# One-hot generation in the node-selection loop: linear selection table with a reciprocal-square-root activation in place of the quadratic form with Relu

A Trainium2 kernel in Tile, reviewed for correctness before it was run.

## The reference

~~~python
import numpy as np
import jax
import jax.numpy as jnp
def _softmax(x, axis=-1):
    return jax.nn.softmax(x, axis=axis)
def _gelu(x):
    return jax.nn.gelu(x, approximate=True)
def _silu(x):
    return jax.nn.silu(x)
def _sigmoid(x):
    return jax.nn.sigmoid(x)
def _layernorm(x, axis=-1, eps=1e-05):
    m = jnp.mean(x, axis=axis, keepdims=True)
    v = jnp.var(x, axis=axis, keepdims=True)
    return (x - m) / jnp.sqrt(v + eps)
def _scatter_add(tgt, idx, src, axis=0):
    return tgt.at[idx].add(src)
def _segment_sum(src, seg, n):
    return jax.ops.segment_sum(src, seg, n)
kernel_name = 'mk_gnn_preln_d1_gnn_r8_0cdbfd'
def setup_inputs(seed: int=0):
    np.random.seed(seed)
    _w = jnp.asarray
    def _rec_inputs():
        import jax
        import jax.numpy as jnp
        _gk = jax.random.key(seed)
        x = -0.0008691 + 1 * jax.random.normal(jax.random.fold_in(_gk, 1), (6250, 128), jnp.float32)
        _s = jax.random.randint(jax.random.fold_in(_gk, 2), (100000,), 0, 6250, jnp.int32)
        _d = jax.random.randint(jax.random.fold_in(_gk, 3), (100000,), 0, 6250, jnp.int32)
        _loop = jnp.arange(6250, dtype=jnp.int32)
        src = jnp.concatenate([_s, _d, _loop])
        dst = jnp.concatenate([_d, _s, _loop])
        _o = jnp.argsort(dst, stable=True)
        src = src[_o]
        dst = dst[_o]
        return (x, src, dst)
    x, src, dst = _rec_inputs()
    def _L0_gnn_setup():
        import jax, jax.numpy as jnp
        import numpy as np
        N_NODES = 1250
        N_EDGES = 80000
        IN_CH = 128
        OUT_CH = 128
        key = jax.random.key(seed)
        k1, k2, k3, k4 = jax.random.split(key, 4)
        x = jax.random.normal(k1, (N_NODES, IN_CH), dtype=jnp.float32)
        edge_index = jax.random.randint(k2, (2, N_EDGES), 0, N_NODES, dtype=jnp.int64)
        bound = 1.0 / np.sqrt(2 * IN_CH)
        W = jax.random.uniform(k3, (OUT_CH, 2 * IN_CH), dtype=jnp.float32, minval=-bound, maxval=bound)
        b = jax.random.uniform(k4, (OUT_CH,), dtype=jnp.float32, minval=-bound, maxval=bound)
        return {'x': x, 'W': W, 'b': b, 'edge_index': edge_index}
    _L0_gnn_all = _L0_gnn_setup()
    _L0_gnn_in = {k: v for k, v in _L0_gnn_all.items() if k in ('W', 'b')}
    del _L0_gnn_all
    return {'x': x, 'src': src, 'dst': dst, 'L0_gnn_W': _L0_gnn_in['W'], 'L0_gnn_b': _L0_gnn_in['b']}
def reference(x, src, dst, L0_gnn_W, L0_gnn_b):
    import jax
    import jax.numpy as jnp
    def _L0_gnn_ref(x, W, b, edge_index):
        import jax, jax.numpy as jnp
        import numpy as np
        N_NODES = 1250
        N_EDGES = 80000
        IN_CH = 128
        OUT_CH = 128
        src, dst = (edge_index[0], edge_index[1])
        x_i = x[dst]
        x_j = x[src]
        feat = jnp.concatenate([x_i, x_j - x_i], axis=-1)
        msg = feat @ W.T + b
        out = jax.ops.segment_max(msg, dst, num_segments=x.shape[0])
        return jnp.where(jnp.isfinite(out), out, 0.0)
    edge_index = jnp.stack([src, dst])
    h = jnp.maximum(_layernorm(x, axis=-1), 0.0)
    x = x + _L0_gnn_ref(h, L0_gnn_W, L0_gnn_b, edge_index)
    return x
_drawn_inputs = setup_inputs
def setup_inputs(seed=0):
    import zlib
    import numpy as np
    out = dict(_drawn_inputs(seed))
    spreads = {}
    factors = {}
    for name, (base, spread) in spreads.items():
        noise = np.random.default_rng([zlib.crc32(name.encode()), seed]).standard_normal(out[name].shape)
        drawn = base * np.exp(spread * noise) if base else spread * noise
        out[name] = jnp.asarray(drawn.astype(out[name].dtype))
    for name, factor in factors.items():
        out[name] = (out[name] * factor).astype(out[name].dtype)
    return out
~~~

## The kernel before

This version passed the check below.

Parts that the change does not touch are left out, as marked.

~~~python
import math
from contextlib import ExitStack
import concourse.bass as bass
import concourse.tile as tile
from concourse import mybir
from concourse.masks import make_identity
F32 = mybir.dt.float32
F32R = mybir.dt.float32r
F16 = mybir.dt.float16
BF16 = mybir.dt.bfloat16
I32 = mybir.dt.int32
I16 = mybir.dt.int16
AF = mybir.ActivationFunctionType
ALU = mybir.AluOpType
PSUM = bass.MemoryType.PSUM
DRAM = bass.MemoryType.DRAM
P = 128
FMAX = float.fromhex("0x1.fffffep+127")
FMAXR = float.fromhex("0x1.ffep+127")
VMAX = 1.0e30
WMAX = 1.0e30
EPS = 1e-5
MAGIC = 12582912.0
L = 125
LD = 49
WIN = 1792
NBLK = WIN // P
HWIN = 1024
SH = 41
NS = 472
ST = 576
OV = 136
GR = 396
MENDK = 64
U = 6
GB = 8
TL = 10
UL = 6
MID = 62
MG = 4
SQ = 64
WN = 14
PB = 12
DB = PB + 13
def divisor_near(n, target, most):
    return min((d for d in range(1, most + 1) if n % d == 0), key=lambda d: abs(d - target))
def gnn_kernel(tc, x, src, dst, W, b, out):
    nc = tc.nc
    N, C = x.shape
    E = src.shape[0]
    Q = N // L
    assert C == P and Q * L == N and Q <= 50 and P * LD >= N and E >= 2 * HWIN and N < 1 << DB - PB
    KROW = 50
    GQ = 10
    NG = GR // U
    assert GR % U == 0 and GR + OV <= ST and NS <= ST and 2 * WIN <= 1 << PB
    STEP = round(E * LD / N)
    LASTD = N - (P - 1) * LD
    PARTS = ((0, 112), (112, L))
    deg = E / N
    near = [min(max(round((P * i + P / 2) / deg - WN / 2), 0), LD - WN) for i in range(NBLK)]
    DPARTS = ((0, 4, 168), (4, 8, 204), (8, 12, 232), (12, 16, 262), (16, 20, 292), (20, 24, 324), (24, 28, 356), (28, 32, 386),
              (32, LD, GR + 1))
    SG = Q - MG
    q_base = Q * L
    V = nc.vector
    G_ = nc.gpsimd
    A_ = nc.scalar
    T_ = nc.tensor
    S_ = nc.sync
    NPAD = P * LD
    def at(ap, offset, pattern):
        return bass.AP(tensor=ap.tensor, offset=ap.offset + offset, ap=pattern)
    def gather(o, table, idx):
        G_.indirect_dma_start(out=o, out_offset=None, in_=table,
                              in_offset=bass.IndirectOffsetOnAxis(ap=idx, axis=0))
    def iota(o, pattern, base, mult):
        G_.iota(o, pattern=pattern, base=base, channel_multiplier=mult, allow_small_or_imprecise_dtypes=True)
    with ExitStack() as ctx:
        const = ctx.enter_context(tc.tile_pool(name="const", bufs=1))
        dram = ctx.enter_context(tc.tile_pool(name="dram", bufs=1, space=DRAM))
        Bt = dram.tile([NPAD, C], F32, name="Bt")
        XA = dram.tile([N, C], F32, name="XA")
        SC = dram.tile([2, 1], I32, name="SC")
        LT = dram.tile([P * ST, 1], I32, name="LT")
        M = dram.tile([P * (GR + 2), C], F32, name="M")
        M_v = M.rearrange("(k p) c -> p k c", p=P)
        bad = const.tile([1, 1], I32, name="bad")
        ident = const.tile([P, P], F32, name="ident")
        wT = const.tile([P, 2 * C], F32, name="wT")
        bb = const.tile([L, C], F32, name="bb")
        eps = const.tile([L, 1], F32, name="eps")
        with ExitStack() as body:
            body.enter_context(tc.manual_schedule())
            keep = body.enter_context(tc.tile_pool(name="keep", bufs=1))
            identb = keep.tile([P, P], BF16, name="identb")
            Bp = keep.tile([L + 1, 2, Q, C], F32R, name="Bp")
            Sel = keep.tile([P, Q, L + 1], F16, name="Sel")
            acc = keep.tile([P, Q * (L + 1)], F32, name="acc")
            X = keep.tile([P, Q * C], F32, name="X")
            IQ = keep.tile([P, Q, NBLK], BF16, name="IQ")
            IW = keep.tile([P, WN, NBLK], BF16, name="IW")
            IL = keep.tile([P, LD, NBLK], BF16, name="IL")
            T3 = keep.tile([P, 3, P, NBLK], BF16, name="T3")
            TQ, TD, TV = (T3[:, i] for i in range(3))
            Vb = [keep.tile([P, 512], F16, name=f"Vb{i}") for i in range(2)]
            Vf = [keep.tile([P, 512], F16, name=f"Vf{i}") for i in range(2)]
            zero = keep.tile([P, 512], BF16, name="zero")
            ridx = keep.tile([P, GR], I32, name="ridx")
            slim = keep.tile([P, GR], F32, name="slim")
            lane_dl = keep.tile([P, NS], I32, name="lane_dl")
            badc = keep.tile([P, 32], F32, name="badc")
            ones = keep.tile([P, P], F32, name="ones")
            nbias = keep.tile([P, LD + 1], F32, name="nbias")
            ends = keep.tile([P, LD + 1], F32, name="ends")
            last_e = keep.tile([P, LD], I32, name="last_e")
            lane = keep.tile([P, 1], F32, name="lane")
            shift_v = keep.tile([P, 2], F32, name="shift_v")
            shift_u = keep.tile([P, 1], F32, name="shift_u")
            shift_f = keep.tile([P, 1], F32, name="shift_f")
            over_ = keep.tile([P, 1], F32, name="over_")
            mend_i = keep.tile([P, 1], I32, name="mend_i")
            mend = keep.tile([P, C], F32, name="mend")
            none = keep.tile([P, C], F32, name="none")
# ... lines 125 to 134 left out
            def stream_step():
# ... lines 136 to 138 left out
                G = ring(i)
# ... lines 140 to 148 left out
            with ExitStack() as pre:
                pool = pre.enter_context(tc.tile_pool(name="pre", bufs=1))
                ps_d = pre.enter_context(tc.tile_pool(name="ps_d", bufs=1, space=PSUM))
                ps_t = pre.enter_context(tc.tile_pool(name="ps_t", bufs=2, space=PSUM))
                ps_m = pre.enter_context(tc.tile_pool(name="ps_m", bufs=2, space=PSUM))
                dup = ps_d.tile([P, WIN], F32, name="dup")
# ... lines 155 to 160 left out
                w_sb = pool.tile([P, 2 * C], F32, name="w_sb")
                bsrc = pool.tile([33, C], F32, name="bsrc")
# ... lines 163 to 165 left out
                xs = X[:L].rearrange("l (q c) -> l q c", c=C)
                def load_x(q0):
                    for e, (p0, p1) in zip((S_, S_), PARTS):
                        e.dma_start(xs[p0:p1, q0:q0 + GQ], x_l[p0:p1, q0:q0 + GQ])
                load_x(0)
                S_.dma_start(w_sb, W)
                for r in (0, 32):
                    S_.dma_start(bsrc[r:r + 1], at(b, 0, [[C, 1], [1, C]]))
                nthr = pool.tile([P, 1], F32, name="nthr")
                startc = pool.tile([P, 1], F32, name="startc")
                iota(nthr, [[1, 1]], 1, -LD)
                iota(startc, [[1, 1]], 0, STEP)
                G_.affine_select(out=startc, in_=startc, compare_op=ALU.not_equal, fill=float(HWIN), base=0,
                                 pattern=[[1, 1]], channel_multiplier=1)
                G_.affine_select(out=startc, in_=startc, compare_op=ALU.not_equal, fill=float(E - HWIN), base=1 - P,
                                 pattern=[[1, 1]], channel_multiplier=1)
                nthr2 = pool.tile([P, 1], F32, name="nthr2")
                iota(nthr2, [[1, 1]], 1, -2 * LD)
                iota(lane, [[1, 1]], 0, 1)
                make_identity(nc, ident)
                G_.memset(ones, 1.0)
                wrow = pool.tile([P, L + 1], F16, name="wrow")
                wmask = pool.tile([P, Q], F16, name="wmask")
                iota(wrow, [[4, L + 1]], 2 - 4 * MID, 0)
                G_.affine_select(out=wrow, in_=wrow, compare_op=ALU.is_ge, fill=-2.0, base=SQ - 1,
                                 pattern=[[0, L + 1]], channel_multiplier=-1)
                G_.memset(wmask, 0.0)
                for step_, base in ((1, 0), (1, SQ)):
                    G_.affine_select(out=wmask, in_=wmask, compare_op=ALU.not_equal, fill=1.0, base=base,
                                     pattern=[[step_, Q]], channel_multiplier=-1)
                G_.memset(eps, EPS)
                spare = acc[:1, 4 * GQ * C:]
                mrow = spare[:, :2 * (L + 1)].rearrange("o (r m) -> o r m", r=2)
                mrow16 = pool.tile([1, 2, L + 1], F16, name="mrow16")
                half = pool.tile([1, 1], F32, name="half")
                iota(mrow[:, 0], [[1, L + 1]], -MID, 0)
                G_.memset(half, 0.5)
                row = pool.tile([P, 2, LD + 1], F32, name="row")
                iota(row[:, 0], [[1, LD + 1]], 0, 0)
                iota(row[:, 1], [[1, LD + 1]], 1, 0)
                frow = spare[:, 256:256 + 2 * C].rearrange("o (r c) -> o r c", r=2)
                G_.memset(frow[:, 0], -FMAXR)
                G_.memset(frow[:, 1], 0.0)
                G_.memset(shift_u, float(L - MID))
                G_.memset(shift_v[:, :1], L + 0.5)
                G_.memset(shift_v[:, 1:], float(L))
                G_.memset(shift_f, L - MID + 0.5)
                G_.memset(none, -FMAX)
                KA = pool.tile([P, 64 + WIN], I16, name="KA")
                KB = pool.tile([P, 64 + WIN], I16, name="KB")
                dlc_ = pool.tile([P, 64 + WIN + 2], BF16, name="dlc_")
# ... lines 217 to 221 left out
                kbias = pool.tile([P, 1], F32, name="kbias")
                bsel = pool.tile([P, L], F32R, name="bsel")
                brow = pool.tile([P, 2 * C], F32R, name="brow")
# ... lines 225 to 227 left out
                for r in (0, 32):
                    V.memset(bsel[r:r + 1].bitcast(F32), 1.0)
                V.memset(zero, 0.0)
                for v in Vb + Vf:
                    V.memset(v, 0.0)
                    V.memset(v[32:64], 1.0)
                def make_sel(q0, q1):
                    V.tensor_tensor(Sel[:, q0:q1],
                                    wmask[:, q0:q1].rearrange("k (q o) -> k q o", o=1).to_broadcast([P, q1 - q0, L + 1]),
                                    wrow.rearrange("k (o m) -> k o m", o=1).to_broadcast([P, q1 - q0, L + 1]), ALU.mult)
                make_sel(0, 30)
                warm = pool.tile([P, 1], F32, name="warm")
                A_.activation(warm, nthr2, AF.Sign)
                sums = pool.tile([P, 2], F32, name="sums")
                begin = pool.tile([P, 1], F32, name="begin")
                begin_i = pool.tile([P, 1], I32, name="begin_i")
                eq = [T3[:, i].rearrange("p l b -> p (l b)") for i in range(3)]
                junk = [t[:, 64:].bitcast(BF16) for t in (KA, KB)]
                for i in range(2):
                    A_.activation(junk[i][:, :HWIN], win0[:, i * HWIN:i * HWIN + HWIN], AF.Sign, scale=2.0, bias=nthr2,
                                  accum_out=sums[:, i:i + 1])
                A_.activation(mrow16[:, 0], mrow[:, 0], AF.Square, bias=half)
                A_.activation(mrow[:, 1], mrow[:, 0], AF.Square, scale=2.0, bias=half)
                V.scalar_tensor_tensor(begin, sums[:, 0:1], -0.5, startc, op0=ALU.mult, op1=ALU.add)
                V.scalar_tensor_tensor(begin, sums[:, 1:2], -0.5, begin, op0=ALU.mult, op1=ALU.add)
                V.tensor_scalar_min(begin, begin, float(E - WIN))
                V.tensor_copy(begin_i, begin)
                swin = pool.tile([P, WIN + 8], I32, name="swin")
                dwin = pool.tile([P, WIN], I32, name="dwin")
                big = pool.tile([P, WIN], F32, name="big")
                gather(swin[:, :WIN], src.rearrange("(e o) -> e o", o=1), begin_i[:, 0:1])
                gather(dwin, dst.rearrange("(e o) -> e o", o=1), begin_i[:, 0:1])
                stats = pool.tile([L, Q, 6], F32, name="stats")
                mv = pool.tile([L, Q, 2], F32, name="mv")
                rstd = pool.tile([L, Q], F32, name="rstd")
                nmr = pool.tile([L, Q], F32, name="nmr")
                def moments(q0, q1):
                    for q in range(q0, q1):
                        V.bn_stats(stats[:, q], xs[:, q])
                    for q in range(q0, q1):
                        V.bn_aggr(mv[:, q], stats[:, q])
                def scales(q0, q1):
                    r = rstd[:, q0:q1]
                    A_.activation(r, mv[:, q0:q1, 1], AF.Sqrt, bias=eps)
                    return lambda: inverse(q0, q1)
                def inverse(q0, q1):
                    r = rstd[:, q0:q1]
                    V.reciprocal(r, r)
                    V.scalar_tensor_tensor(nmr[:, q0:q1], mv[:, q0:q1, 0], -1.0, r, op0=ALU.mult, op1=ALU.mult)
                w12 = pool.tile([P, C], F32, name="w12")
                V.tensor_sub(w12, w_sb[:, :C], w_sb[:, C:])
                negI = pool.tile([P, P], F32R, name="negI")
                hs = [pool.tile([L, 2, C], F32, name=f"hs{i}") for i in range(2)]
                hT = [pool.tile([P, 2, P], F32, name=f"hT{i}") for i in range(2)]
# ... lines 282 to 285 left out
                p = ps_m.tile([P, 512], F32, name="pm")
# ... lines 287 to 292 left out
                neg = pool.tile([P, P], BF16, name="neg")
                V.tensor_scalar_mul(neg, identb, -100.0)
                negb = pool.tile([P, P], BF16, name="negb")
                two_i = pool.tile([P, P], BF16, name="two_i")
                V.tensor_scalar_mul(negb, identb, -1.0)
                V.tensor_scalar_mul(two_i, identb, 2.0)
                for r in range(2):
                    S_.dma_start(Bp[L:L + 1, r, MG:].bitcast(F32), at(frow, r * C, [list(frow.ap[0]), [0, SG], [1, C]]))
                    S_.dma_start(Bp[L:L + 1, r, :MG].bitcast(F32), at(frow, C, [list(frow.ap[0]), [0, MG], [1, C]]))
                S_.dma_start(M_v[:, 0], none)
                V.tensor_copy(IQ, row[:, 0, :Q].rearrange("p (q o) -> p q o", o=1).to_broadcast([P, Q, NBLK]))
                V.tensor_copy(IL, row[:, 1, :LD].rearrange("p (q o) -> p q o", o=1).to_broadcast([P, LD, NBLK]))
                for i in range(NBLK):
                    V.tensor_scalar_add(IW[:, :, i], row[:, 1, :WN], float(near[i]))
                V.tensor_scalar(nbias, row[:, 0], -2.0, -1.0, op0=ALU.mult, op1=ALU.add)
                for j, w_ in enumerate((swin, dwin)):
                    S_.dma_start(SC[j:j + 1], w_[:1, :1])
                for q0 in range(GQ, Q, GQ):
                    load_x(q0)
                kk = pool.tile([P, NS], F32, name="kk")
                iota(kk, [[1, NS]], 1, 0)
                lrow = pool.tile([1, P], F32, name="lrow")
                iota(lrow, [[ST, P]], 0, 0)
                cnt_x = pool.tile([P, 1], F32, name="cnt_x")
                dpad = pool.tile([P, 1], F32, name="dpad")
                body_m = pool.tile([P, 1], F32, name="body_m")
                for t_, all_, last in ((cnt_x, 2 * LD - WIN, 2 * (LASTD + 1) - WIN), (dpad, LD + 1, LD + 2), (body_m, 1, 0)):
                    G_.memset(t_, float(all_))
                    G_.affine_select(out=t_, in_=t_, compare_op=ALU.not_equal, fill=float(last), base=1 - P,
                                     pattern=[[1, 1]], channel_multiplier=1)
                S_.dma_start(at(Bt, N * C, [[C, NPAD - N], [1, C]]), zero[:NPAD - N, :2 * C].bitcast(F32))
                fl = pool.tile([P, 2 * NBLK], F32, name="fl")
                fin_ = big[:, :2 * C]
                def finite(t, n_, m_, c):
                    for v, op, o in ((VMAX, ALU.is_lt, badc[:m_, c:c + 1]), (-VMAX, ALU.is_gt, badc[:m_, c + 1:c + 2])):
                        V.tensor_scalar(fin_[:m_, :n_], t, v, None, op0=op, op1=ALU.add, accum_out=o)
                        V.tensor_scalar(o, o, -1.0, float(n_), op0=ALU.mult, op1=ALU.add)
                def found():
                    V.tensor_tensor(fl[:, :1], sums[:, :1], sums[:, 1:], ALU.add)
                    V.tensor_tensor(fl[:, :1], fl[:, :1], fl[:, :1], ALU.mult)
                    V.tensor_scalar(fl[:, :1], fl[:, :1], float((2 * HWIN - 1) ** 2), None, op0=ALU.is_ge)
                    V.scalar_tensor_tensor(badc[:, 8:9], lane, 1.0, fl[:, :1], op0=ALU.is_ge, op1=ALU.mult)
                spread = {}
                def spread_begin():
                    p = ps_t.tile([P, 2 * P], F32, name="ptb", tag="pt")
                    T_.matmul(p[:1, :P], begin, ident, start=True, stop=True)
                    spread["p"] = p
                def apart():
                    V.tensor_copy(bs[:, :P], spread.pop("p")[:1, :P])
                    V.tensor_tensor(bs[:, P:2 * P - 1], bs[:, 1:P], bs[:, :P - 1], ALU.subtract)
                    V.tensor_scalar(bs[:, 2 * P:3 * P - 1], bs[:, P:2 * P - 1], float(WIN), None, op0=ALU.is_ge, op1=ALU.add,
                                    accum_out=badc[:1, 9:10])
                    V.tensor_scalar(badc[:1, 10:11], bs[:, P - 1:P], float(E - WIN), None, op0=ALU.is_lt)
                def sel_rows():
                    V.scalar_tensor_tensor(mrow[:, 1], mrow16[:, 0], 2.0, mrow[:, 1], op0=ALU.mult, op1=ALU.subtract)
                    V.tensor_scalar_add(mrow[:, 1], mrow[:, 1], 1.25)
                    V.tensor_copy(mrow16[:, 0], mrow[:, 1])
                    V.tensor_tensor(mrow16[:, 1], mrow[:, 1], mrow16[:, 0], ALU.subtract)
                bs = spare[:, 512:512 + 3 * P - 1]
                NP_ = Q // 2
                steps = [dict() for _ in range(NP_)]
                stage = acc[:L, :4 * GQ * C].rearrange("l (g q c) -> l g q c", g=4, c=C)
                def scaled(k):
                    for j in range(2):
                        q = 2 * k + j
                        A_.activation(hs[k % 2][:, j], xs[:, q], AF.Relu, scale=rstd[:, q:q + 1], bias=nmr[:, q:q + 1])
                def turn(k):
                    pt = ps_t.tile([P, 2, P], F32, name="pt")
                    for j in range(2):
                        T_.transpose(pt[:, j, :L], hs[k % 2][:, j], ident[:L, :L])
                    A_.copy(hT[k % 2][:, :, :L], pt[:, :, :L])
                def where(k):
                    g, o = divmod(2 * k, GQ)
                    return g % 2, o
                def product(k):
                    pm = steps[k]["pm"] = ps_m.tile([P, 2, 2 * C], F32, name="pm")
                    T_.matmul(pm[:L], bsel, brow.rearrange("k (o c) -> k o c", o=1).to_broadcast([P, 2, 2 * C]),
                              start=True, stop=False)
                    for j in range(2):
                        T_.matmul(pm[:L, j], hT[k % 2][:, j, :L], wT, start=False, stop=j == 1)
# ... lines 373 to 396 left out
                vm = pool.tile([P, WIN], BF16, name="vm")
                q16 = pool.tile([P, WIN], BF16, name="q16")
                q2 = eq[2].bitcast(I16)
                gk = KB[:, 64:]
                d16 = pool.tile([P, WIN], I16, name="d16")
                s16 = pool.tile([P, WIN], I16, name="s16")
# ... lines 403 to 436 left out
                own = pool.tile([P, WIN], BF16, name="own")
# ... lines 438 to 455 left out
                def split():
                    flush(0)
                    renamed(vm, -float(L))
                    renamed(q16, float(SG))
                def mine():
                    V.tensor_tensor(own, dlc, s16, ALU.is_equal)
                    def mm():
                        for c0 in range(0, WIN, 512):
                            c1 = min(c0 + 512, WIN)
                            T_.matmul(dup[:, c0:c1], neg, own[:, c0:c1], start=False, stop=False)
                    queue.append(mm)
                    flush(1)
                among = {i: [] for i in range(SH + 1)}
                among[5] += [lambda: A_.copy(KB[:, 64:], KA[:, 63:63 + WIN])]
                among[10] += [mine]
                among[12] += [lambda: outside(0.0), lambda: outside(float(LD + 1))]
                among[2] += [lambda: twice(count(negb), gk, 0.0, ALU.is_lt)]
                among[16] += [lambda: twice(count(negb), q16, float(MG), ALU.is_lt)]
                among[18] += [split]
                among[15] += [lambda: V.scalar_tensor_tensor(pk, dlc, float(1 << DB), big, op0=ALU.mult, op1=ALU.add)]
                among[4] += [sel_rows]
                among[6] += [found]
                among[4] += [spread_begin]
                among[16] += [lambda: finite(w_sb, 2 * C, P, 18), lambda: finite(bsrc[:1], C, 1, 20)]
                among[6] += [apart]
                later = {}
                for q0, at_ in ((GQ, (1, 2, 3, 5)), (2 * GQ, (8, 10, 11, 13)), (3 * GQ, (17, 19, 20, 22)),
                                (4 * GQ, (26, 28, 29, 31))):
                    among[at_[0]].append(lambda a=q0: moments(a, a + GQ // 2))
                    among[at_[1]].append(lambda a=q0: moments(a + GQ // 2, a + GQ))
                    among[at_[2]].append(lambda a=q0: later.__setitem__(a, scales(a, a + GQ)))
                    among[at_[3]].append(lambda a=q0: later[a]())
                for i in range(1, 35):
                    among[i].append(lambda: ln(1))
                for i, lag in enumerate(lags):
                    shift(lag, i == 0)
                    for f in among[i]:
                        f()
                far()
                flush(0)
                make_sel(30, Q)
                u = swin
                pos_h = pool.tile([P, 1], F32, name="pos_h")
                u_mid = pool.tile([P, 1], F32, name="u_mid")
# ... lines 500 to 502 left out
                HW = WIN // 2
                for a in (0, HW):
                    A_.activation(sgn[:, a:a + HW], dup[:, a:a + HW], AF.Sign, scale=-1.0, bias=pos_h)
                for r in range(2):
                    S_.dma_start(Sel[KROW + r:KROW + r + 1],
                                 at(mrow16, r * (L + 1), [list(mrow16.ap[0]), [0, Q], [1, L + 1]]))
                less = junk[0]
                V.tensor_tensor(less[:, 1:], d16[:, 1:], d16[:, :WIN - 1], ALU.is_lt)
                V.memset(less[:, :1], 0.0)
                ln(6)
                for a in (0, HW):
                    if a:
                        V.tensor_copy(u_mid, u[:, HW:HW + 1])
                    V.tensor_tensor_scan(u[:, 1 + a:1 + a + HW], sgn[:, a:a + HW], ones[:, :1].to_broadcast([P, HW]),
                                         u_mid if a else 0.0, op0=ALU.add, op1=ALU.add)
                V.tensor_tensor(pk, pk, u[:, :WIN], ALU.bitwise_or)
                nres = pool.tile([P, 1], F32, name="nres")
                V.tensor_scalar(nres, u[:, WIN:WIN + 1], -0.5, float(WIN), op0=ALU.mult, op1=ALU.add)
                rows = pool.tile([1, 5, P + 2], F32, name="rows")
                cols_ = pool.tile([P, 2], I32, name="cols_")
                def spread_a():
                    p = ps_m.tile([P, 512], F32, name="pm")
                    T_.matmul(p[:1, :P], nres, ident, start=True, stop=True)
                    V.tensor_scalar_add(rows[:, 0, :P], p[:1, :P], -float(GR))
                    V.memset(rows[:, 1], 0.0)
# ... lines 528 to 533 left out
                def spread_b():
                    p = ps_m.tile([P, 512], F32, name="pm")
# ... lines 536 to 551 left out
                def turned(s, t, h):
                    h0, h1 = h * 32, h * 32 + 32
                    pt = ps_t.tile([P, 32, NBLK], F32, name="ptb", tag="pt")
# ... lines 555 to 557 left out
                own_n = pool.tile([P, 4], F32, name="own_n")
                obias = pool.tile([P, 1], F32, name="obias")
                def own_last(j):
                    c0, c1 = j * 512, min(j * 512 + 512, WIN)
                    n = c1 - c0
                    p = ps_m.tile([P, 512], F32, name="pm")
# ... lines 564 to 625 left out
                sdl_f = pool.tile([P, 1], F32, name="sdl_f")
                heads = pool.tile([P, 2], F32, name="heads")
# ... lines 628 to 630 left out
                p = ps_m.tile([P, 512], F32, name="pm")
# ... lines 632 to 636 left out
            with ExitStack() as main:
                Rp = main.enter_context(tc.tile_pool(name="Rp", bufs=1))
                R = Rp.tile([P, LD, C], F32, name="R")
                mid = ExitStack()
                hot = mid.enter_context(tc.tile_pool(name="hot", bufs=1))
                ohp = mid.enter_context(tc.tile_pool(name="ohp", bufs=6))
                two = mid.enter_context(tc.tile_pool(name="two", bufs=2))
                ps_z = mid.enter_context(tc.tile_pool(name="ps_z", bufs=3, space=PSUM))
                ps_s = mid.enter_context(tc.tile_pool(name="ps_s", bufs=2, space=PSUM))
                ps_v = mid.enter_context(tc.tile_pool(name="ps_v", bufs=1, space=PSUM))
# ... lines 647 to 649 left out
                NT = len(tiles)
                assert len(units) == 2 * NT and all(n % 2 == 0 for _, n in units)
                OHQs = [hot.tile([P, m, SQ, NBLK], BF16, name=f"OHQ{m}") for m in (UL, TL - UL)]
                OHDs = [hot.tile([P, m, WN, NBLK], BF16, name=f"OHD{m}") for m in (UL, TL - UL)]
                OHL = hot.tile([P, LD, NBLK], BF16, name="OHL")
                pvs = {}
                def pieces(u_):
                    l0, nl = units[u_]
                    OHQ, OHD = OHQs[u_ % 2], OHDs[u_ % 2]
# ... lines 659 to 676 left out
                def mats(u_, a, z):
# ... lines 678 to 680 left out
                    if off == 0 and a == 0:
                        pvs[t] = ps_v.tile([P, 512], F32, name="pv")
                        T_.matmul(pvs[t][:, :n], zero[:, :P], zero[:, :n], start=True, stop=True)
                    OHQ, OHD = OHQs[u_ % 2], OHDs[u_ % 2]
                    pv = pvs[t][:, :n].rearrange("q (l d) -> q l d", d=LD)
                    for l in range(a, min(z, nl), 2):
                        for i in range(NBLK):
                            w = OHQ[:, l:l + 2, :, i].rearrange("p l q -> p (l q)")
                            if l0 + l + 2 < P:
                                todo = ((pv[:, off + l:off + l + 2, near[i]:near[i] + WN], OHD[:, l:l + 2, :, i]),)
                            else:
                                todo = ((pv[:, off + l, near[i]:near[i] + WN], OHD[:, l, :, i]),
                                        (pv[:, off + l + 1], OHL[:, :, i]))
                            for o, m in todo:
                                T_.matmul(o, w, m, start=False, stop=True, skip_group_check=True)
                def square(t):
                    n = cols[t]
                    v = Vb[t % 2][:, :n].rearrange("q (h l d) -> q h l d", l=2, d=LD)
                    pv = pvs[t][:, :n].rearrange("q (h l d) -> q h l d", l=2, d=LD)
                    for j in range(2):
                        src_ = pv[SQ * j:SQ * j + Q, :, j]
                        k0, k1 = SQ * j, SQ * j + Q
                        A_.activation(v[:Q, :, j], src_, AF.Identity, bias=shift_u[k0:k1])
                        A_.activation(v[SQ:SQ + Q, :, j], src_, AF.Square, bias=shift_f[k0:k1])
                    A_.activation(Vf[t % 2][:Q, :n], Vb[t % 2][:Q, :n], AF.Identity, bias=shift_v[:Q, 1:])
                    A_.activation(Vf[t % 2][SQ:SQ + Q, :n], Vb[t % 2][:Q, :n], AF.Square, bias=shift_v[:Q, :1])
                own_b = {}
                def load_own(t):
                    c0 = tiles[t][0] * LD
                    nb = cols[t] // 98
                    own_b[t] = two.tile([98, 5, C], F32, name="ownb", bufs=1)
                    S_.dma_start(own_b[t][:, :nb], Bt[c0:c0 + cols[t]].rearrange("(k r) c -> r k c", r=98))
                def put_own(t):
                    c0 = tiles[t][0] * LD
                    z = ps_z.tile([P, 512], F32, name="z")
                    for k in range(cols[t] // 98):
                        T_.transpose(z[:, k * 98:k * 98 + 98], own_b[t][:, k], ident[:98, :98])
                    A_.copy(acc[:, c0:c0 + cols[t]], z[:, :cols[t]])
                plan = {}
                between = []
                fill = {"most": 6}
                def at_pair(p, i, f):
                    plan.setdefault((p // 2, i + 12 * (p % 2)), []).append(f)
                for p in range(2 * NT):
# ... lines 725 to 729 left out
                    if p + 3 < len(units):
                        at_pair(p, 0, lambda u_=p + 3: (between.extend(pieces(u_)), fill.update(most=6)))
                        for i in range(6, 12):
                            at_pair(p, i, lambda i=i: fill.update(most=11 - i))
                for t in range(NT - 1):
                    at_pair(2 * t, 1, lambda t=t: load_own(t + 1))
# ... lines 736 to 745 left out
                for f in pieces(2):
                    f()
                twos = [*range(MG), *range(SG, Q)]
                ones_ = list(range(MG, SG))
                order = []
                for k in range(Q // 2):
                    order.append([twos.pop(0) if k % 3 == 1 and twos else ones_.pop(0), ones_.pop(0)])
                assert not twos and not ones_
                slots = [[((Vf, x % SG), (Vb, x % SG + SG)) if x < MG or x >= SG else ((Vb, x),) for x in o] for o in order]
                pairs = [(t, i) for t in range(NT) for i in range(0, Q, 2)]
                def one_hots(t, i):
                    n = cols[t]
                    both = []
                    for j in range(2):
                        both.append([])
                        for f, q in slots[i // 2][j]:
                            z = ps_z.tile([P, 512], F32, name="z")
                            oh = ohp.tile([L + 1, TL * LD], F32R, name="oh")
                            T_.matmul(z[:L + 1, :n], Sel[:, order[i // 2][j]], f[t % 2][:, :n], start=True, stop=True)
                            A_.activation(oh[:, :n], z[:L + 1, :n], AF.Relu)
                            both[-1].append((oh, q))
                    return both
                oh = one_hots(*pairs[0])
                acc2 = None
                to_get = [(d, k1) for d0, d1, k1 in DPARTS for d in range(d0, d1)]
                wait, early = 3, 16
                def get_rows(limit):
                    n = 0
                    while to_get and n < limit and state["ran"] >= min(to_get[0][1] + U, GR):
                        d, k1 = to_get.pop(0)
                        gather(R[:, d], M[:(k1 + 1) * P, :], last_e[:, d:d + 1])
                        n += 1
                def more_rows(to):
                    n = 0
                    while len(between) > fill["most"]:
                        between.pop(0)()
                    while True:
                        if state["gathered"] < NG and state["ran"] > (state["gathered"] - GB + 1) * U:
                            gather_group()
# ... lines 785 to 795 left out
                def find_ends():
                    e1 = two.tile([P, LD + 1], F32, name="e1", bufs=1)
                    w = two.tile([P, 4, LD], F32, name="ew", bufs=1)
# ... lines 799 to 813 left out
                def judge():
                    z = ps_z.tile([P, 512], F32, name="z")
                    T_.matmul(z[:1, :32], ones[:, :1], badc, start=True, stop=True)
                    bsum = two.tile([1, 1], F32, name="bsum", bufs=1)
                    V.tensor_reduce(bsum, z[:1, :32], axis=mybir.AxisListType.X, op=ALU.add)
                    V.tensor_copy(bad, bsum)
                for k, (t, i) in enumerate(pairs):
                    n = cols[t]
                    c0 = tiles[t][0] * LD
                    if i == 0:
                        acc2 = two.tile([P, 2, TL * LD], F32, name="acc2", bufs=1)
# ... lines 825 to 827 left out
                    ps = ps_s.tile([P, 2, 512], F32, name="ps")
# ... lines 829 to 846 left out
                    if t in (1, 2):
                        c = (t - 1) * (Q // 2) + i // 2
                        dump = two.tile([P, NS], BF16, name="dump", bufs=1)
# ... lines 850 to 862 left out
                ps_f = main.enter_context(tc.tile_pool(name="ps_f", bufs=4, space=PSUM))
                acc_v = acc[:, :P * LD].rearrange("c (p d) -> c d p", d=LD)
                FS = (0, 4, 8, 12, 16, 20, 24, 27, 31, 35, 39, 43, 46, 49)
                for d0, d1 in zip(FS, FS[1:]):
                    m = d1 - d0
                    pl = P if d1 <= LASTD else P - 1
                    p = ps_f.tile([P, 4, P], F32, name="pf")
# ... lines 870 to 876 left out
        EB = divisor_near(E, P, P)
        beyond = nc.values_load(bad[0:1, 0:1], min_val=0, max_val=1 << 24)
        with tc.If(beyond > 0):
            with tc.tile_pool(name="any", bufs=1) as pool, tc.tile_pool(name="any2", bufs=2) as work, \
                    tc.tile_pool(name="ps_a", bufs=2, space=PSUM) as ps_a:
                BT = pool.tile([P, N], F32, name="BT")
                best = pool.tile([P, N], F32, name="best")
                V.memset(best, -FMAX)
                for n in range(Q):
                    t = work.tile([L, C], F32, name="t")
                    nc.sync.dma_start(t, Bt[n * L:(n + 1) * L, :])
                    p = ps_a.tile([P, P], F32, name="pa")
                    T_.transpose(p[:, :L], t, ident[:L, :L])
                    V.tensor_copy(BT[:, n * L:(n + 1) * L], p[:, :L])
                sd = pool.tile([1, 2, EB], I32, name="sd")
# ... lines 892 to 899 left out
                for n in range(Q):
                    R = work.tile([L, C], F32, name="R")
                    a = work.tile([L, C], F32, name="a")
                    xo = work.tile([L, C], F32, name="xo")
                    none = work.tile([L, C], F32, name="none")
                    mask = work.tile([L, C], I32, name="mask")
                    st = work.tile([L, 8], F32, name="st")
                    hT = work.tile([P, P], F32, name="hT")
# ... lines 908 to 913 left out
                    p = ps_a.tile([P, P], F32, name="pa")
                    T_.transpose(p[:, :L], a, ident[:L, :L])
                    A_.activation(hT[:, :L], p[:, :L], AF.Relu)
                    p = ps_a.tile([P, P], F32, name="pa")
                    T_.matmul(p[:L], hT[:, :L], wT[:, C:], start=True, stop=True)
                    V.tensor_tensor(a, p[:L], bb, ALU.add)
                    p = ps_a.tile([P, P], F32, name="pa")
# ... lines 921 to 927 left out
_INS = ["x", "src", "dst", "L0_gnn_W", "L0_gnn_b"]
def kernel(**inputs):
# ... lines 930 to 934 left out
    for name in _INS:
        a = np.ascontiguousarray(inputs[name])
        arrays[f"in_{name}"] = a
        args.append(nc.dram_tensor(f"in_{name}", a.shape, mybir.dt.from_np(a.dtype), kind="ExternalInput").ap())
    args.append(nc.dram_tensor("out_x", inputs["x"].shape, F32, kind="ExternalOutput").ap())
# ... lines 940 to 944 left out
~~~

## The change

The change builds each one-hot block from a linear distance instead of a quadratic one. `Sel` now yields `z = ZW * (value - row)`, and a single ScalarE activation `1/sqrt(|FMAX*z + 1|)` turns an exact zero into 1 and any other integer distance into 0. This drops the squared copies in `Vb`, the shifted tiles `Vf`, the fp16 hi/lo constant rows and their DMA. The far half of the doubled node blocks is covered by `2 * MG` extra `Sel` columns whose constant row carries the offset `L`.

~~~diff
--- before.py
+++ after.py
@@ -36,8 +36,9 @@
 GB = 8
 TL = 10
 UL = 6
 MID = 62
+ZW = 4.0
 MG = 4
 SQ = 64
 WN = 14
 PB = 12
@@ -49,9 +50,9 @@
     N, C = x.shape
     E = src.shape[0]
     Q = N // L
     assert C == P and Q * L == N and Q <= 50 and P * LD >= N and E >= 2 * HWIN and N < 1 << DB - PB
-    KROW = 50
+    KROW = 64
     GQ = 10
     NG = GR // U
     assert GR % U == 0 and GR + OV <= ST and NS <= ST and 2 * WIN <= 1 << PB
     STEP = round(E * LD / N)
@@ -94,18 +95,17 @@
             body.enter_context(tc.manual_schedule())
             keep = body.enter_context(tc.tile_pool(name="keep", bufs=1))
             identb = keep.tile([P, P], BF16, name="identb")
             Bp = keep.tile([L + 1, 2, Q, C], F32R, name="Bp")
-            Sel = keep.tile([P, Q, L + 1], F16, name="Sel")
+            Sel = keep.tile([P, Q + 2 * MG, L + 1], F16, name="Sel")
             acc = keep.tile([P, Q * (L + 1)], F32, name="acc")
             X = keep.tile([P, Q * C], F32, name="X")
             IQ = keep.tile([P, Q, NBLK], BF16, name="IQ")
             IW = keep.tile([P, WN, NBLK], BF16, name="IW")
             IL = keep.tile([P, LD, NBLK], BF16, name="IL")
             T3 = keep.tile([P, 3, P, NBLK], BF16, name="T3")
             TQ, TD, TV = (T3[:, i] for i in range(3))
             Vb = [keep.tile([P, 512], F16, name=f"Vb{i}") for i in range(2)]
-            Vf = [keep.tile([P, 512], F16, name=f"Vf{i}") for i in range(2)]
             zero = keep.tile([P, 512], BF16, name="zero")
             ridx = keep.tile([P, GR], I32, name="ridx")
             slim = keep.tile([P, GR], F32, name="slim")
             lane_dl = keep.tile([P, NS], I32, name="lane_dl")
@@ -114,11 +114,9 @@
             nbias = keep.tile([P, LD + 1], F32, name="nbias")
             ends = keep.tile([P, LD + 1], F32, name="ends")
             last_e = keep.tile([P, LD], I32, name="last_e")
             lane = keep.tile([P, 1], F32, name="lane")
-            shift_v = keep.tile([P, 2], F32, name="shift_v")
             shift_u = keep.tile([P, 1], F32, name="shift_u")
-            shift_f = keep.tile([P, 1], F32, name="shift_f")
             over_ = keep.tile([P, 1], F32, name="over_")
             mend_i = keep.tile([P, 1], I32, name="mend_i")
             mend = keep.tile([P, C], F32, name="mend")
             none = keep.tile([P, C], F32, name="none")
@@ -183,34 +181,17 @@
                 iota(nthr2, [[1, 1]], 1, -2 * LD)
                 iota(lane, [[1, 1]], 0, 1)
                 make_identity(nc, ident)
                 G_.memset(ones, 1.0)
-                wrow = pool.tile([P, L + 1], F16, name="wrow")
-                wmask = pool.tile([P, Q], F16, name="wmask")
-                iota(wrow, [[4, L + 1]], 2 - 4 * MID, 0)
-                G_.affine_select(out=wrow, in_=wrow, compare_op=ALU.is_ge, fill=-2.0, base=SQ - 1,
-                                 pattern=[[0, L + 1]], channel_multiplier=-1)
-                G_.memset(wmask, 0.0)
-                for step_, base in ((1, 0), (1, SQ)):
-                    G_.affine_select(out=wmask, in_=wmask, compare_op=ALU.not_equal, fill=1.0, base=base,
-                                     pattern=[[step_, Q]], channel_multiplier=-1)
                 G_.memset(eps, EPS)
                 spare = acc[:1, 4 * GQ * C:]
-                mrow = spare[:, :2 * (L + 1)].rearrange("o (r m) -> o r m", r=2)
-                mrow16 = pool.tile([1, 2, L + 1], F16, name="mrow16")
-                half = pool.tile([1, 1], F32, name="half")
-                iota(mrow[:, 0], [[1, L + 1]], -MID, 0)
-                G_.memset(half, 0.5)
                 row = pool.tile([P, 2, LD + 1], F32, name="row")
                 iota(row[:, 0], [[1, LD + 1]], 0, 0)
                 iota(row[:, 1], [[1, LD + 1]], 1, 0)
                 frow = spare[:, 256:256 + 2 * C].rearrange("o (r c) -> o r c", r=2)
                 G_.memset(frow[:, 0], -FMAXR)
                 G_.memset(frow[:, 1], 0.0)
                 G_.memset(shift_u, float(L - MID))
-                G_.memset(shift_v[:, :1], L + 0.5)
-                G_.memset(shift_v[:, 1:], float(L))
-                G_.memset(shift_f, L - MID + 0.5)
                 G_.memset(none, -FMAX)
                 KA = pool.tile([P, 64 + WIN], I16, name="KA")
                 KB = pool.tile([P, 64 + WIN], I16, name="KB")
                 dlc_ = pool.tile([P, 64 + WIN + 2], BF16, name="dlc_")
@@ -227,16 +208,11 @@
                 V.memset(brow.bitcast(F32), 0.0)
                 for r in (0, 32):
                     V.memset(bsel[r:r + 1].bitcast(F32), 1.0)
                 V.memset(zero, 0.0)
-                for v in Vb + Vf:
+                for v in Vb:
                     V.memset(v, 0.0)
-                    V.memset(v[32:64], 1.0)
-                def make_sel(q0, q1):
-                    V.tensor_tensor(Sel[:, q0:q1],
-                                    wmask[:, q0:q1].rearrange("k (q o) -> k q o", o=1).to_broadcast([P, q1 - q0, L + 1]),
-                                    wrow.rearrange("k (o m) -> k o m", o=1).to_broadcast([P, q1 - q0, L + 1]), ALU.mult)
-                make_sel(0, 30)
+                    V.memset(v[KROW:KROW + 1], 1.0)
                 warm = pool.tile([P, 1], F32, name="warm")
                 A_.activation(warm, nthr2, AF.Sign)
                 sums = pool.tile([P, 2], F32, name="sums")
                 begin = pool.tile([P, 1], F32, name="begin")
@@ -245,10 +221,8 @@
                 junk = [t[:, 64:].bitcast(BF16) for t in (KA, KB)]
                 for i in range(2):
                     A_.activation(junk[i][:, :HWIN], win0[:, i * HWIN:i * HWIN + HWIN], AF.Sign, scale=2.0, bias=nthr2,
                                   accum_out=sums[:, i:i + 1])
-                A_.activation(mrow16[:, 0], mrow[:, 0], AF.Square, bias=half)
-                A_.activation(mrow[:, 1], mrow[:, 0], AF.Square, scale=2.0, bias=half)
                 V.scalar_tensor_tensor(begin, sums[:, 0:1], -0.5, startc, op0=ALU.mult, op1=ALU.add)
                 V.scalar_tensor_tensor(begin, sums[:, 1:2], -0.5, begin, op0=ALU.mult, op1=ALU.add)
                 V.tensor_scalar_min(begin, begin, float(E - WIN))
                 V.tensor_copy(begin_i, begin)
@@ -308,8 +282,14 @@
                 for j, w_ in enumerate((swin, dwin)):
                     S_.dma_start(SC[j:j + 1], w_[:1, :1])
                 for q0 in range(GQ, Q, GQ):
                     load_x(q0)
+                G_.memset(Sel, 0.0)
+                for o, n_, first_ in ((0, Q, 0), (Q, MG, 0), (Q + MG, MG, SG)):
+                    G_.affine_select(out=Sel[:, o:o + n_], in_=Sel[:, o:o + n_], compare_op=ALU.not_equal, fill=ZW,
+                                     base=first_, pattern=[[1, n_], [0, L + 1]], channel_multiplier=-1)
+                for o, n_, off in ((0, Q, 0), (Q, 2 * MG, L)):
+                    iota(Sel[KROW:KROW + 1, o:o + n_], [[0, n_], [-int(ZW), L + 1]], int(ZW) * (MID + off), 0)
                 kk = pool.tile([P, NS], F32, name="kk")
                 iota(kk, [[1, NS]], 1, 0)
                 lrow = pool.tile([1, P], F32, name="lrow")
                 iota(lrow, [[ST, P]], 0, 0)
@@ -342,13 +322,8 @@
                     V.tensor_tensor(bs[:, P:2 * P - 1], bs[:, 1:P], bs[:, :P - 1], ALU.subtract)
                     V.tensor_scalar(bs[:, 2 * P:3 * P - 1], bs[:, P:2 * P - 1], float(WIN), None, op0=ALU.is_ge, op1=ALU.add,
                                     accum_out=badc[:1, 9:10])
                     V.tensor_scalar(badc[:1, 10:11], bs[:, P - 1:P], float(E - WIN), None, op0=ALU.is_lt)
-                def sel_rows():
-                    V.scalar_tensor_tensor(mrow[:, 1], mrow16[:, 0], 2.0, mrow[:, 1], op0=ALU.mult, op1=ALU.subtract)
-                    V.tensor_scalar_add(mrow[:, 1], mrow[:, 1], 1.25)
-                    V.tensor_copy(mrow16[:, 0], mrow[:, 1])
-                    V.tensor_tensor(mrow16[:, 1], mrow[:, 1], mrow16[:, 0], ALU.subtract)
                 bs = spare[:, 512:512 + 3 * P - 1]
                 NP_ = Q // 2
                 steps = [dict() for _ in range(NP_)]
                 stage = acc[:L, :4 * GQ * C].rearrange("l (g q c) -> l g q c", g=4, c=C)
@@ -472,9 +447,8 @@
                 among[2] += [lambda: twice(count(negb), gk, 0.0, ALU.is_lt)]
                 among[16] += [lambda: twice(count(negb), q16, float(MG), ALU.is_lt)]
                 among[18] += [split]
                 among[15] += [lambda: V.scalar_tensor_tensor(pk, dlc, float(1 << DB), big, op0=ALU.mult, op1=ALU.add)]
-                among[4] += [sel_rows]
                 among[6] += [found]
                 among[4] += [spread_begin]
                 among[16] += [lambda: finite(w_sb, 2 * C, P, 18), lambda: finite(bsrc[:1], C, 1, 20)]
                 among[6] += [apart]
@@ -492,9 +466,8 @@
                     for f in among[i]:
                         f()
                 far()
                 flush(0)
-                make_sel(30, Q)
                 u = swin
                 pos_h = pool.tile([P, 1], F32, name="pos_h")
                 u_mid = pool.tile([P, 1], F32, name="u_mid")
                 V.memset(u[:, :1], 0)
@@ -502,11 +475,8 @@
                 sgn = eq[0]
                 HW = WIN // 2
                 for a in (0, HW):
                     A_.activation(sgn[:, a:a + HW], dup[:, a:a + HW], AF.Sign, scale=-1.0, bias=pos_h)
-                for r in range(2):
-                    S_.dma_start(Sel[KROW + r:KROW + r + 1],
-                                 at(mrow16, r * (L + 1), [list(mrow16.ap[0]), [0, Q], [1, L + 1]]))
                 less = junk[0]
                 V.tensor_tensor(less[:, 1:], d16[:, 1:], d16[:, :WIN - 1], ALU.is_lt)
                 V.memset(less[:, :1], 0.0)
                 ln(6)
@@ -700,11 +670,8 @@
                     for j in range(2):
                         src_ = pv[SQ * j:SQ * j + Q, :, j]
                         k0, k1 = SQ * j, SQ * j + Q
                         A_.activation(v[:Q, :, j], src_, AF.Identity, bias=shift_u[k0:k1])
-                        A_.activation(v[SQ:SQ + Q, :, j], src_, AF.Square, bias=shift_f[k0:k1])
-                    A_.activation(Vf[t % 2][:Q, :n], Vb[t % 2][:Q, :n], AF.Identity, bias=shift_v[:Q, 1:])
-                    A_.activation(Vf[t % 2][SQ:SQ + Q, :n], Vb[t % 2][:Q, :n], AF.Square, bias=shift_v[:Q, :1])
                 own_b = {}
                 def load_own(t):
                     c0 = tiles[t][0] * LD
                     nb = cols[t] // 98
@@ -750,20 +717,21 @@
                 order = []
                 for k in range(Q // 2):
                     order.append([twos.pop(0) if k % 3 == 1 and twos else ones_.pop(0), ones_.pop(0)])
                 assert not twos and not ones_
-                slots = [[((Vf, x % SG), (Vb, x % SG + SG)) if x < MG or x >= SG else ((Vb, x),) for x in o] for o in order]
+                slots = [[((Q + (x if x < MG else x - SG + MG), x % SG), (x, x % SG + SG)) if x < MG or x >= SG else ((x, x),)
+                          for x in o] for o in order]
                 pairs = [(t, i) for t in range(NT) for i in range(0, Q, 2)]
                 def one_hots(t, i):
                     n = cols[t]
                     both = []
                     for j in range(2):
                         both.append([])
-                        for f, q in slots[i // 2][j]:
+                        for sel, q in slots[i // 2][j]:
                             z = ps_z.tile([P, 512], F32, name="z")
                             oh = ohp.tile([L + 1, TL * LD], F32R, name="oh")
-                            T_.matmul(z[:L + 1, :n], Sel[:, order[i // 2][j]], f[t % 2][:, :n], start=True, stop=True)
-                            A_.activation(oh[:, :n], z[:L + 1, :n], AF.Relu)
+                            T_.matmul(z[:L + 1, :n], Sel[:, sel], Vb[t % 2][:, :n], start=True, stop=True)
+                            A_.activation(oh[:, :n], z[:L + 1, :n], AF.Abs_reciprocal_sqrt, bias=1.0, scale=FMAX)
                             both[-1].append((oh, q))
                     return both
                 oh = one_hots(*pairs[0])
                 acc2 = None
~~~

## The check

The check is the build for the chip, then a run in the instruction-level simulator with its race detector on. The run must end, and the outputs must be finite and agree with the reference within bounds. The ways it can end:

A. it passes
B. a data race: two accesses to the same memory (SBUF, PSUM or DRAM) that nothing orders, a PSUM bank conflict among them
C. a semaphore race: a wait that different increments can meet, or an increment or clear that is not ordered with a wait and can change what the wait sees
D. deadlock or hang: instructions wait on each other for ever, whether the build finds the cycle, the simulator stops, or the run times out
E. NaN or inf turns up in an output or on the way
F. wrong values: finite, but they differ from the reference by more than the check allows
G. a read of memory that was never written or still holds another tile's data, or an access out of bounds
H. the build refuses the kernel: no space, an operand or instruction that the hardware rules do not allow, or a check of the builder such as low-precision accumulation
I. the chip stops the program with an error

## The review, before the run

**Selection algebra.** `square` still writes `Vb[:Q] = pv + (L - MID) = pv + 63`. `Sel` holds `ZW` at partition x for column x, and `Sel[KROW]` holds `4*(62 + off) - 4*m`. With `Vb[KROW] = 1`, `z = 4*(pv + 125 + off - m)`, which is zero at `m = pv + 125 + off`.
- The old form was `-2*(u - (m - 62))^2 + 1` with `u = pv + 63`, so it peaked at the same m with value 1.
- For the old `Vf`, u was raised by `L`, which equals `off = L` now.

**Extra columns.** The `affine_select` triple `(Q + MG, MG, SG)` fills where `SG + idx - p == 0`, so p = 46..49. The slot formula `Q + (x if x < MG else x - SG + MG)` gives 50..53 for x = 0..3 and 54..57 for x = 46..49. These match the fills and stay below `Q + 2*MG = 58`. The `(sel, q)` order keeps the old table pairing: offset column with `x % SG`, plain column with `x % SG + SG`.

**Exactness.** The constant row runs from 248 to -252, or from 748 to 248, in multiples of 4, all exact in fp16. `Vb` is integer. Products accumulate in fp32, so z is exactly 0 or at least 4 in magnitude.

**Activation numerics.** This place deserves the least trust.
- At z = 0, `FMAX*0 + 1 = 1`, giving 1.
- At |z| >= 4, `FMAX*4` overflows fp32 to ±inf, and the absolute value under the root gives exactly 0.
- Exact zero is essential because row L of `Bp` holds `-FMAXR`. A residue of 2.7e-20 would add about 9e18 to the sums.
- The Trainium skill's activation-table page says the affine is an fp32 fma and infinities take a special result, so the overflow is real. The infinity lives only inside the instruction; `oh` receives 0 or 1. No 0*inf arises, since the scale is finite.
- The remaining doubt is whether the builder and simulator accept `Abs_reciprocal_sqrt`. The skill's ScalarE page warns about accuracy of `Rsqrt` and `Reciprocal`, which are different members. A table error near 1 would be harmless: `FMAXR` has 2^-12 of headroom below 2^128.
- `bias=1.0` is a float rather than a tile, while `eps` used a tile. This is a small build risk.

**Uninitialised reads.** `G_.memset(Sel, 0.0)` covers all 58 columns and 128 partitions before the fills. `V.memset(v, 0.0)` covers `Vb`, and `v[KROW:KROW + 1]` is then set to 1. `square` writes only rows `:Q` = 0..49, so row 64 survives every trip. The old writes to `v[SQ:SQ + Q]`, which would have hit row 64, are removed.

**Partition starts.** `KROW` moved from 50 to 64, so the `iota` and the memset start on a quadrant. The DMA into rows 50 and 51 is gone.

**Ordering.** `Sel` is written by GpSimd alone: memset, selects, then `iota` on partition 64. PE reads it much later, in `one_hots`. The dependencies run through the same tile and are tracked. The inserted GpSimd work follows the window gathers and waits on nothing that depends on it. `Vb` keeps its `t % 2` rotation.

**Rings and banks.** `one_hots` makes the same number of `z` and `oh` tiles per pair: two per doubled entry, one otherwise. The `ps_z` and `ohp` rotations are therefore unchanged, and so are the PSUM groups (`start=True, stop=True`).

**Space.** `Sel` grows by 8*126*2 = 2016 bytes per partition. Removing the two `Vf` tiles frees 2048, and `shift_v`, `shift_f`, `wrow`, `wmask`, `mrow16` and `half` go too. The budget shrinks.

**Leftovers.** Visible uses of `make_sel`, `sel_rows`, `mrow`, `half`, `Vf`, `shift_v` and `shift_f` are all deleted. `frow` and `bs` keep their own ranges of `spare`.

**Row L.** An empty entry, pv = 0, hits m = 125 in plain columns. In offset columns m = 250 is out of range, so the result is all zeros. pv = -125 hits row L of tables below `MG`, which hold 0. All of this matches the previous version.

Chances: A 0.80, B 0.02, C 0.01, D 0.02, E 0.04, F 0.04, G 0.01, H 0.05, I 0.01.

Forecast: A

## The result

The version produced NaN or inf.

~~~text
NonfiniteError: dt.float32@z_1663_set:[[512, 126], [1, 490]]_scaled_and_biased has 61250 nonfinite elements, 99.20634920634922%
~~~

## Why

**The fault.** It lies in two places in the change. `ZW = 4.0` makes every entry of `z` zero or a multiple of 4. The new activation in `one_hots` then multiplies by the largest fp32 number:

`A_.activation(oh[:, :n], z[:L + 1, :n], AF.Abs_reciprocal_sqrt, bias=1.0, scale=FMAX)`

`FMAX` is `0x1.fffffep+127`, about 3.4e38. Where `z` is 0, the affine gives 1. Where `z` is 4 or -4 or further out, `FMAX*z + 1` is past the fp32 range and becomes an infinity. The simulator tests the scaled and biased value for finiteness before the function is applied, and it stopped there. What the function would have returned never came into play.

**The count agrees.** The view is 126 partitions by 490 columns, which is `L + 1` by `TL*LD`. That makes 61740 elements. The tool reports 61250 nonfinite, so 490 are finite. In one column `z = 4*(c - m)`, with c fixed and m running over the rows, so at most one row can be zero. With 490 finite elements in 490 columns, each column has exactly one match. The other 125 rows of each column overflow, and 125/126 is the printed 99.206 per cent.

So the count is what the `Sel` table, its constant row and `Vb` were meant to give for this tile; it does not show that each match falls in the right row. The overflow is the design itself: it turns every non-match into an infinity so that the reciprocal root becomes exactly 0. Every tile with a non-match trips the same test, so the first such activation to run would stop the program.

**What is unrelated.** The move of `KROW` to 64, the extra `2 * MG` columns, the `slots` rewrite and the removal of `Vf`, `make_sel` and `sel_rows` do not cause the message.

**Repair.** No repaired run is shown. Lowering `scale` is not enough. For any finite argument the exact function is at least 1/sqrt(FMAX), about 5.4e-20. Row `L` of `Bp` holds `-FMAXR` in its first slice (`r = 0`) for entries from `MG` up, so a non-match there would add about 1.8e19 in magnitude to the sum.

One small repair that keeps the linear table uses a function that reaches exact 0 from a finite argument (not run):

~~~python
A_.activation(z[:L + 1, :n], z[:L + 1, :n], AF.Square)
A_.activation(oh[:, :n], z[:L + 1, :n], AF.Relu, scale=-1.0, bias=1.0)
~~~

A match gives 1. A non-match gives at most 1 - 16, which Relu turns into 0. `Vb` is fp16, so |z| stays below about 2.7e5 and its square is finite. This removes the infinity rather than hiding it from the check, at the price of a second ScalarE pass per one-hot. Restoring the whole quadratic form (table, squared copies, `Vf`) with a single `AF.Relu` returns to the form that passed.

**Not settled.** The run ended here, so the offset columns, the value of `Abs_reciprocal_sqrt` at 1 and the final outputs remain untested.

## On a chip

Nothing shown says that a chip would be harmed. The Trainium skill's page on activation tables says that an infinite result of the affine takes a per-function special result, so if that result is 0 for both infinities and the function gives 1 at 1, the one-hots would be right, but the page gives no such values for `Abs_reciprocal_sqrt`. What is established is that the simulator objects; the chip's behaviour is open.

## The review in hindsight

The review found the very overflow and then dismissed it: "The infinity lives only inside the instruction; `oh` receives 0 or 1." It assumed that only stored values are tested for finiteness; no code or page supported that, and the check's own wording for E is an output "or on the way". It gave E 0.04.

The same passage claims that the absolute value under the root "gives exactly 0". The skill page it leaned on says that infinities take a per-function special result and does not give that result for this function.

The code gave two warnings. `scale=FMAX` on multiples of `ZW = 4.0` makes 125 of 126 rows infinite in every matched column by construction, so this was no rare edge case. The printed code elsewhere uses finite sentinels: `-FMAX` and `-FMAXR` stand where minus infinity could, and the old Relu path passed the same check. A change that makes infinity the normal case breaks that habit.

The review's remaining doubts, whether the function and the float bias would be accepted, did not stop the run: it got past the build and evaluated the affine. Its selection algebra fits the tool's count.

## What to carry to other kernels

For an activation, work out the range of `scale * in + bias` over all elements, not only the range of the function's result; here the simulator tested that intermediate and stopped on an infinity. When a trick depends on overflow to reach an exact zero, look for a function that reaches zero from a finite argument, such as Relu. Before weakening such a trick, check what the residue will be multiplied by: next to a sentinel near the fp32 maximum, even 5e-20 is not small.
